# A change to a kernel

A Trainium2 kernel in raw Bass. Each change is traced through the code before it is run; then its result is given, and at the end why.

## The inputs

From the reference program:

~~~python
kernel_name = 'mk_sandwich_d1_jaxref_r4_b61a87'
_drawn_inputs = setup_inputs
def setup_inputs(seed: int=0):
    np.random.seed(seed)
    _w = jnp.asarray
    def _L0_attn_setup():
        import jax, jax.numpy as jnp
        import numpy as np
        N_IN = 256
        KSIZE = 31
        PAD_L = 30
        HEADS = 16
        key = jax.random.key(seed)
        k1, k2 = jax.random.split(key)
        B, T, C = (2, 512, N_IN)
        x = jax.random.normal(k1, (B, T, C), dtype=jnp.float32)
        w_lin = jax.random.normal(k2, (HEADS * KSIZE, C), dtype=jnp.float32) * (1.0 / np.sqrt(C))
        return {'x': x, 'w_lin': w_lin}
    _L0_attn_in = _L0_attn_setup()
    def _L0_ffn_setup():
        import jax, jax.numpy as jnp
        import numpy as np
        HIDDEN = 256
        MOE_FF = 128
        SHARED_FF = 704
        NUM_EXPERTS = 16
        TOP_K = 2
        NORM_TOPK = True
        key = jax.random.key(seed)
        ks = jax.random.split(key, 8)
        s = 0.02
        return {'layer_input': jax.random.normal(ks[0], (1, 512, HIDDEN), dtype=jnp.float32), 'gate_w': jax.random.normal(ks[1], (NUM_EXPERTS, HIDDEN), dtype=jnp.float32) * s, 'w_gate_up': jax.random.normal(ks[2], (NUM_EXPERTS, HIDDEN, 2 * MOE_FF), dtype=jnp.float32) * s, 'w_down': jax.random.normal(ks[3], (NUM_EXPERTS, MOE_FF, HIDDEN), dtype=jnp.float32) * s, 'shared_w_gate': jax.random.normal(ks[4], (SHARED_FF, HIDDEN), dtype=jnp.float32) * s, 'shared_w_up': jax.random.normal(ks[5], (SHARED_FF, HIDDEN), dtype=jnp.float32) * s, 'shared_w_down': jax.random.normal(ks[6], (HIDDEN, SHARED_FF), dtype=jnp.float32) * s, 'shared_gate_w': jax.random.normal(ks[7], (1, HIDDEN), dtype=jnp.float32) * s}
    _L0_ffn_in = _L0_ffn_setup()
    _d = {'L0_attn_x': _L0_attn_in['x'], 'L0_attn_w_lin': _L0_attn_in['w_lin'], 'L0_ffn_gate_w': _L0_ffn_in['gate_w'], 'L0_ffn_w_gate_up': _L0_ffn_in['w_gate_up'], 'L0_ffn_w_down': _L0_ffn_in['w_down'], 'L0_ffn_shared_w_gate': _L0_ffn_in['shared_w_gate'], 'L0_ffn_shared_w_up': _L0_ffn_in['shared_w_up'], 'L0_ffn_shared_w_down': _L0_ffn_in['shared_w_down'], 'L0_ffn_shared_gate_w': _L0_ffn_in['shared_gate_w']}
    _x0 = _d['L0_attn_x']
    _d['L0_attn_x'] = jax.random.normal(jax.random.fold_in(jax.random.key(seed), 1), (4, 2048, 256), dtype=_x0.dtype)
    del _x0
    return _d
def setup_inputs(seed=0):
    import zlib
    import numpy as np
    out = dict(_drawn_inputs(seed))
    spreads = {}
    factors = {}
    for name, (base, spread) in spreads.items():
        noise = np.random.default_rng([zlib.crc32(name.encode()), seed]).standard_normal(out[name].shape)
        drawn = base * np.exp(spread * noise) if base else spread * noise
        out[name] = jnp.asarray(drawn.astype(out[name].dtype))
    for name, factor in factors.items():
        out[name] = (out[name] * factor).astype(out[name].dtype)
    return out
~~~

## The kernel

This version passes the check below. Parts that the changes do not touch are left out, as marked.

~~~python
from contextlib import ExitStack
import concourse.bass as bass
from concourse import mybir
F32 = mybir.dt.float32
F32R = mybir.dt.float32r
BF16 = mybir.dt.bfloat16
U32 = mybir.dt.uint32
I32 = mybir.dt.int32
ALU = mybir.AluOpType
ACT = mybir.ActivationFunctionType
AX = mybir.AxisListType
P = 128
BATCH, SEQ, C = 4, 2048, 256
T = BATCH * SEQ
HEADS, KS, HC = 16, 31, 16
CC = C // P
J = 32
HALVES = 2
NB = T // J // HALVES
NBB = SEQ // J
HS, NG = 4, 4
SLOT_C = C // HS
MW = SLOT_C + HS
CB = 8
NCH = NB // CB
NT = T // P
FF, E, MF = 704, 16, 128
FT = 6
FL = FF - (FT - 1) * P
GW = 18
# ... lines 31 to 38 left out
def build_program(nc, x, xp, wd, gw, wsh, wdn, we, out):
    first_d = nc.dram_tensor("first_stores", [8, P, 4], F32).ap()
    xn_d = nc.dram_tensor("xn_scratch", [BATCH, NBB + 1, J, C], F32).ap()
    yn_d = nc.dram_tensor("yn_scratch", [NT, P, C], F32).ap()
    ynt_d = nc.dram_tensor("ynt_scratch", [NT, P, CC, P], F32).ap()
    x2_d = nc.dram_tensor("x2_scratch", [NT, P, C], F32).ap()
    sh_d = nc.dram_tensor("shared_scratch", [4 * FIRST, P, C], F32).ap()
    yg_d = nc.dram_tensor("expert_rows", [SLOTS, C], F32).ap()
    with ExitStack() as ctx:
        def sb(name, shape, dt=F32):
            return ctx.enter_context(nc.sbuf_tensor(name, shape, dt))
        ident = sb("ident", [P, P])
        ones = sb("ones", [P, P])
        neg_half = sb("neg_half", [P, 4])
        eps = sb("eps", [P, 4])
        logits = sb("logits", [P, NT, GW])
        slots = sb("slots", [P, NT, TOPK], U32)
        share = sb("share", [P, NT, TOPK])
# ... lines 57 to 63 stand in the diff
                 sb("dh", [P, FT, C], F32R), low.put("dl", [P, FT, C], F32R, 4 * CC * 2 * FF)]
        raw = low.put("graw", [P, CC, 2 * FF], F32, 0), low.put("draw", [P, FT, C], F32, 4 * CC * 2 * FF)
        sems = {n: ctx.enter_context(nc.semaphore("sh_" + n)) for n in Shared.SEMS}
        rows = Area(ctx, nc, "rows", 3 * 8192)
# ... lines 68 to 74 stand in the diff
        so = sb("so", [P, 4, C])
        s_kept = ctx.enter_context(nc.semaphore("kept"))
        x_full = ctx.enter_context(nc.semaphore("e_x_full"))
        yo_out = [ctx.enter_context(nc.semaphore(f"e_yo_out{k}")) for k in range(8)]
        xg_in = [ctx.enter_context(nc.semaphore(f"e_xg_in{k}")) for k in range(8)]
        with ExitStack() as inner:
            parts = Area(inner, nc, "expert_parts", 2 * E * 3 * C * 4)
            eh = parts.put("eh", [P, E, 3 * C], F32R, 0)
            el = parts.put("el", [P, E, 3 * C], F32R, E * 3 * C * 4)
            xg = inner.enter_context(nc.sbuf_tensor("xg", [P, 4, C], F32))
            block = ctx.enter_context(nc.Block())
            leave_last = route_and_share(nc, block, sh, sems, we, split, parts, eh, el, xg, xg_in, turned, ynt_d, yn_d, logits, slots, share, shgate, ids,
                            block_expert, ident, ones, top, so, s_kept, sh_d, x_full, pb)
            experts(nc, block, sh, leave_last, sems, eh, el, xg, xg_in, x_full, yo, yo_out, s_kept, ids, first_d, yn_d, yg_d, ident, ones, block_expert, pb)
        shared_and_combine(nc, block, sh, yo_out, sems, split, turned, ynt_d, x2_d, yg_d, s_kept, sh_d, neg_half, eps, slots, share, shgate, out, pb)
class Area:
    def __init__(self, ctx, nc, name, size):
        self.nc, self.start = nc, -(-nc.sbuf_base // 32) * 32
        ctx.enter_context(nc.sbuf_tensor(name, [P, size // 4 + 8], F32))
    def put(self, name, shape, dt, at):
        return self.nc.alloc_sbuf_tensor_at(name, shape, dt, offset=self.start + at)
class TopTwo:
    EARLY = NT - 8
    def __init__(self, nc, logits, sb, s_step):
        self.nc, self.logits, self.s_step, self.steps = nc, logits, s_step, 0
# ... lines 100 to 102 left out
        self.which = sb("which", [P, TOPK, NT])
# ... lines 104 to 108 left out
    def over_experts(t, n):
        return t[:, :, None].to_broadcast([P, n, E])
    def find(self, ve, lo, hi, pick, rest):
        v, n = self.nc.vector, hi - lo
        lg = self.logits[:, lo:hi, 0:E]
        rv = self.rev[:, None, :].to_broadcast([P, n, E])
        for k in range(TOPK):
            src = lg if k == 0 else rest[:]
            best, which = self.best[:, k, lo:hi], self.which[:, k, lo:hi]
            self.done(ve, v.tensor_reduce(best, src, AX.X, ALU.max))
            self.done(ve, v.tensor_tensor(pick[:], src, self.over_experts(best, n), ALU.is_equal))
            self.done(ve, v.tensor_tensor(pick[:], pick[:], rv, ALU.mult))
            self.done(ve, v.tensor_reduce(which, pick[:], AX.X, ALU.max))
# ... lines 122 to 124 left out
def skewed(eng, count, *work):
# ... lines 126 to 129 left out
                f(i + offset, (q + offset) % 2)
    U = 4 if count - lead - lag >= 8 else 2
    turns = (count - lead - lag) // U
    for i in range(-lead, lag):
        step(i, i % 2)
    with eng.Fori(0, turns) as k:
        for u in range(U):
# ... lines 137 to 143 stand in the diff
    with ExitStack() as ctx:
        def sb(name, shape, dt=F32):
            return ctx.enter_context(nc.sbuf_tensor(name, shape, dt))
        def sem(name):
            return ctx.enter_context(nc.semaphore(name))
        taps_low = Area(ctx, nc, "taps_low", 4 * CC * 2 * J * HEADS)
        wraw = taps_low.put("wraw", [P, CC, 2 * J, HEADS], F32, 0)
        wl = taps_low.put("wl", [P, CC, 2 * J, HEADS], F32R, 0)
        wh = rows.put("wh", [P, CC, 2 * J, HEADS], F32R, 0)
        xt = rows.put("xt", [P, 2, 2, C], F32, 8192)
        xn = rows.put("xn", [P, 2, 2, C], F32, 12288)
        xth = rows.put("xth", [P, 2, 2, C], F32R, 16384)
        xtl = rows.put("xtl", [P, 2, 2, C], F32R, 20480)
        st = sb("st", [P, 2, 2, 6])
        mv = sb("mv", [P, 2, 2, 2])
# ... lines 159 to 165 stand in the diff
        mask = sb("mask", [P, 2, J])
        xr = sb("xr", [P, 2, 2, C])
        rs = sb("rs", [P, 2, HEADS])
        av = sb("av", [P, 2, 2, C])
        st2 = sb("st2", [P, 2, 2, 6])
        mv2 = sb("mv2", [P, 2, 4, 2])
        rstd2 = sb("rstd2", [P, 2, 4])
        shift2 = sb("shift2", [P, 2, 4])
        x2 = sb("x2", [P, 2, 2, C])
        st3 = sb("st3", [P, 2, 2, 6])
# ... lines 176 to 182 stand in the diff
        graw, draw = raw
        zero = sb("zero", [P, C])
        names = """ve_passed sp_passed w_in0 w_in1 w_hi w_lo zeros consts ident_ok places_ok gw_in padded
            x_in0 x_in1 st_ok mv_ok var_ok dev_ok norm_ok xn_ok xn_out0 xn_out1
            psx_full xth_ok xtl_ok psl_full mx_ok sub_ok exp_ok pse_full probs_ok
            xs_in0 xs_in1 am_ok pso_full rs_ok av_ok st2_ok mv2_ok var2_ok dev2_ok norm2_ok
            z_ok xr_in0 xr_in1 x2_ok st3_ok mv3_ok yn_ok psy_full ynt_ok psg_full lg_ok
            x2_out0 x2_out1 yn_out0 yn_out1 ynt_out0 ynt_out1 ynt_first0 ynt_first1 g_in g_hi""".split()
# ... lines 191 to 196 stand in the diff
        def flow(taps_step, product_step):
            for i in range(-4, NPR):
                taps_step(0, i)
            for j in range(2):
                taps_step(0, NPR + j)
                product_step(0, j - 2)
            for i in range(NCH - 3):
# ... lines 204 to 207 left out
            for i in range(6, NPR):
                taps_step(1, i)
            for j in range(2):
                taps_step(1, NPR + j)
# ... lines 212 to 218 left out
        def _(sp):
            def load_x(n):
                sp.wait_ge(s["xn_ok"], n * 2 + 2)
                sp.dma_start(xt[:, n % 2], x_blk[n // NPR, :, bass.ds(n % NPR * 2, 2), :]).then_inc(s[f"x_in{n % 2}"], 16)
            def store_xn(n):
                sp.wait_ge(s["xn_ok"], n * 2 + 6)
                for u in range(2):
                    sp.dma_start(xn_d[n // NPR * 2 + u, 1:, bass.ds(n % NPR * 2, 2), :],
                                 xn[64 * u:64 * u + 64, n % 2]).then_inc(s[f"xn_out{n % 2}"], 16)
            def load_xs(n):
# ... lines 229 to 232 left out
                if n % NCH == 0:
                    for k in range(2):
                        wait_apart(sp, s["sp_passed"], s[f"xn_out{k}"], (n // NCH + 1) * (NPR * 16))
                sp.wait_ge(s["pso_full"], n + 1)
                start = n // NCH * (2 * (NBB + 1)) + n % NCH * CB + n % NCH // (NCH // 2)
                for k in range(HS):
                    sp.dma_start(xbd[32 * k:32 * k + 32, q, :, HC * k:HC * k + HC, :].rearrange("p b r g -> p b (r g)"),
                                 xn_rows[bass.ds(start, CB + 1), :, k * SLOT_C:(k + 1) * SLOT_C].rearrange("b j c -> j b c")
                                 ).then_inc(s[f"xs_in{q}"], 16)
            def load_xr(n):
                sp.wait_ge(s["x2_ok"], n * 2 + 2)
                sp.dma_start(xr[:, n % 2], x_nat[bass.ds(n * 2, 2)].rearrange("t p c -> p t c")).then_inc(s[f"xr_in{n % 2}"], 16)
            def store_x2(n):
                sp.wait_ge(s["x2_ok"], n * 2 + 6)
                sp.dma_start(x2_d[bass.ds(n * 2, 2)].rearrange("t p c -> p t c"), x2[:, n % 2]).then_inc(s[f"x2_out{n % 2}"], 16)
            def store_yn(n):
                sp.wait_ge(s["yn_ok"], n * 2 + 6)
                sp.dma_start(yn_d[bass.ds(n * 2, 2)].rearrange("t p c -> p t c"), yn[:, n % 2]).then_inc(s[f"yn_out{n % 2}"], 16)
# ... lines 251 to 254 left out
            def taps_step(h, i):
                at(h, i + 4, load_x)
                at(h, i + 2, store_xn)
                if h == 0 and i == 0:
                    sp.dma_start(gws[:], gw).then_inc(s["gw_in"], 16)
                    sp.wait_ge(s["zeros"], 1)
                    for a in range(BATCH):
                        sp.dma_start(xn_d[a, 0], zero[0:J, 0:C]).then_inc(s["padded"], 16)
            def product_step(h, i):
# ... lines 264 to 268 left out
                if h == 1 and i == 8:
                    sp.wait_ge(s["psl_full"], HALVES * NPR * 2 + 4)
                    for n in range(2):
                        sp.wait_ge(s[f"ynt_first{n}"], 32)
                    for n in range(2):
                        load_turned(sp, sems, turned[0], ynt_d, n)
# ... lines 275 to 279 left out
        def _(po):
            nc.gpsimd.memset(zero[:], 0.0).then_inc(s["zeros"], 1)
            nc.gpsimd.memset(neg_half[:], -0.5).then_inc(s["consts"], 1)
            nc.gpsimd.memset(eps[:], EPS).then_inc(s["consts"], 1)
            nc.gpsimd.memset(ident[:], 0.0).then_inc(s["consts"], 1)
# ... lines 285 to 288 left out
            def places(i):
# ... lines 290 to 293 left out
                if i == 2:
                    nc.gpsimd.memset(ones[:], 1.0).then_inc(s["consts"], 1)
                    nc.gpsimd.memset(mask[:], 1.0).then_inc(s["consts"], 1)
                    nc.gpsimd.iota(top.iota[:], pattern=[[-1, E]], base=E, channel_multiplier=0).then_inc(s["consts"], 1)
                    po.wait_ge(s["consts"], 6)
                    po.wait_ge(s["places_ok"], 2)
                if 3 <= i < 3 + HS:
# ... lines 301 to 304 left out
                    nc.gpsimd.affine_select(out=mask[part, 0], in_=mask[part, 0], compare_op=ALU.is_ge, fill=0.0, base=-2,
                                            pattern=[[-1, J]], channel_multiplier=1).then_inc(s["places_ok"], 1)
                    nc.gpsimd.affine_select(out=mask[part, 1], in_=mask[part, 1], compare_op=ALU.is_ge, fill=0.0, base=0,
                                            pattern=[[1, J]], channel_multiplier=-1).then_inc(s["places_ok"], 1)
                    po.wait_ge(s["places_ok"], 5 + 4 * k)
                    nc.gpsimd.affine_select(out=mask[part, 1], in_=mask[part, 1], compare_op=ALU.is_ge, fill=0.0, base=J - 2,
                                            pattern=[[-1, J]], channel_multiplier=1).then_inc(s["places_ok"], 1)
                    po.wait_ge(s["places_ok"], 6 + 4 * k)
            def scales(n, q, mv_, rstd_, shift_, k, lo, hi):
                w = hi - lo
                nc.gpsimd.tensor_tensor(rstd_[:, q, lo:hi], mv_[:, q, lo:hi, 1], eps[:, 0:w], ALU.add).then_inc(s[f"var{k}_ok"], 1)
                nc.gpsimd.tensor_tensor(shift_[:, q, lo:hi], zero[:, 0:w], mv_[:, q, lo:hi, 0], ALU.subtract).then_inc(s[f"var{k}_ok"], 1)
                po.wait_ge(s[f"var{k}_ok"], n * 2 + 2)
                nc.gpsimd.tensor_tensor(rstd_[:, q, lo:hi], rstd_[:, q, lo:hi], neg_half[:, 0:w], ALU.pow).then_inc(s[f"dev{k}_ok"], 1)
# ... lines 319 to 338 left out
            def taps_step(h, i):
# ... lines 340 to 342 left out
                if h == 0 and 9 <= i < 13:
                    part = slice((i - 9) % 2 * FF, (i - 9) % 2 * FF + FF)
                    po.wait_ge(s["g_hi"], i - 8)
                    nc.gpsimd.tensor_tensor(gl[:, (i - 9) // 2, part], graw[:, (i - 9) // 2, part],
                                            gh[:, (i - 9) // 2, part].bitcast(F32), ALU.subtract)
                if h == 0 and 13 <= i < 16:
                    po.wait_ge(s["g_hi"], i - 8)
                    nc.gpsimd.tensor_tensor(dl[:, 2 * i - 26:2 * i - 24], draw[:, 2 * i - 26:2 * i - 24],
                                            dh[:, 2 * i - 26:2 * i - 24].bitcast(F32), ALU.subtract)
            def product_step(h, i):
                at(h, i - 2, residual)
                if 0 <= i - 1 < NCH + 2:
                    scales23(h, i - 1)
            po.sem_inc(s["x2_ok"], 4)
            flow(taps_step, product_step)
        @block.vector
        def _(ve):
            for name, credit in (("xtl_ok", 2), ("sub_ok", 4), ("av_ok", 4)):
# ... lines 361 to 385 stand in the diff
                for u in range(2):
                    nc.vector.bn_stats(st[:, q, u], xt[:, q, u]).then_inc(s["st_ok"], 1)
                for u in range(2):
                    wait_apart(ve, s["ve_passed"], s["st_ok"], n * 2 + u + 1)
                    nc.vector.bn_aggr(mv[:, q, u], st[:, q, u]).then_inc(s["mv_ok"], 1)
            def masked(n):
                h, i, q = n // NCH, n % NCH, n % 2
                if i == 0:
                    ve.wait_ge(s["probs_ok"], (h + 1) * J)
# ... lines 395 to 397 left out
                for g in range(NG):
                    nc.vector.tensor_tensor(
                        am[:, q, g],
                        probs[:, bass.ds(i * CB, CB), g, None, :].to_broadcast([P, CB, 2, J]),
                        mask[:, None].to_broadcast([P, CB, 2, J]), ALU.mult).then_inc(s["am_ok"], 1)
            def divided(n):
                q = n % 2
                for t in range(2):
                    m = n * 2 + t
                    pv = pso[q][t][:, 0:NG * MW].rearrange("p (g w) -> p g w", g=NG)
                    ve.wait_ge(s["pso_full"], n + 3)
                    nc.vector.reciprocal(rs[:, t].rearrange("p (k g) -> p g k", g=NG),
                                         pv[:, :, SLOT_C:MW]).then_inc(s["rs_ok"], 1)
                    ve.wait_ge(s["rs_ok"], m + 1)
                    nc.vector.tensor_tensor(
                        av[:, q, t].rearrange("p (k g r) -> p g k r", k=HS, g=NG),
                        pv[:, :, 0:SLOT_C].rearrange("p g (k r) -> p g k r", k=HS),
                        rs[:, t].rearrange("p (k g) -> p g k", g=NG)[:, :, :, None].to_broadcast([P, NG, HS, HC]),
# ... lines 416 to 432 left out
            def taps_step(h, i):
# ... lines 434 to 436 left out
                if h == 0 and i == -2:
                    for c in range(CC):
                        ve.wait_ge(s["w_hi"], c + 1)
                        nc.vector.tensor_tensor(wl[:, c], wraw[:, c], wh[:, c].bitcast(F32), ALU.subtract).then_inc(s["w_lo"], 1)
            def product_step(h, i):
# ... lines 442 to 444 left out
                if h == 1 and i == NCH + 1:
                    split_low(nc, ve, sems, *turned, 0)
            flow(taps_step, product_step)
            top.done(ve, nc.vector.tensor_copy(top.rev[:], top.iota[:]))
            ve.wait_ge(s["lg_ok"], top.EARLY + 2)
            top.find(ve, 0, top.EARLY, pick, rest)
        @block.scalar
        def _(act):
            for c in range(CC):
                act.dma_start(wraw[:, c], wd[:, c]).then_inc(s[f"w_in{c}"], 16)
            act.preload_act_table(ACT.Exp)
            for name, credit in (("xn_ok", 4), ("yn_ok", 4), ("lg_ok", 2)):
                act.sem_inc(s[name], credit)
            def weights_high(c):
                act.wait_ge(s[f"w_in{c}"], 16)
                nc.scalar.activation(wh[:, c], wraw[:, c], ACT.Copy).then_inc(s["w_hi"], 1)
            def normal(n):
                q = n % 2
                act.wait_ge(s["norm_ok"], n + 1)
                if n > 1:
                    act.wait_ge(s[f"xn_out{q}"], n // 2 * 32)
                for u in range(2):
# ... lines 467 to 489 stand in the diff
                    act.wait_ge(s["psg_full"], n * 2 + 2)
                    nc.scalar.activation(logits[:, m:m + 1, :], psy[t][:, None, 0:GW], ACT.Copy).then_inc(s["lg_ok"], 1)
            def centred(n):
                q = n % 2
                act.wait_ge(s["norm2_ok"], n // NCH * (NCH + 2) + n % NCH + 1)
                for t in range(2):
# ... lines 496 to 505 left out
            def turned_out(n):
# ... lines 507 to 511 left out
                for t in range(2):
                    act.wait_ge(s["psy_full"], n * 2 + 2)
                    nc.scalar.activation(ynt[:, q, t], psy[t].rearrange("p (c t) -> p c t", c=CC), ACT.Copy
                                         ).then_inc(s["ynt_ok"], 1)
            def taps_step(h, i):
# ... lines 517 to 524 left out
                if h == 0 and 0 <= i < 4:
                    part = slice(i % 2 * FF, i % 2 * FF + FF)
                    act.dma_start(graw[:, i // 2, part], wsh[:, i // 2, part]).then_inc(s["g_in"], 16)
                if h == 0 and 4 <= i < 7:
                    act.dma_start(draw[:, 2 * i - 8:2 * i - 6], wdn[:, 2 * i - 8:2 * i - 6]).then_inc(s["g_in"], 16)
                if h == 0 and i == 8:
                    act.wait_ge(s["g_in"], 7 * 16)
                if h == 0 and 8 <= i < 12:
                    part = slice(i % 2 * FF, i % 2 * FF + FF)
                    nc.scalar.activation(gh[:, i // 2 - 4, part], graw[:, i // 2 - 4, part], ACT.Copy).then_inc(s["g_hi"], 1)
# ... lines 535 to 537 left out
            def product_step(h, i):
# ... lines 539 to 542 left out
                if h == 1 and i == NCH - 2:
                    split_high(nc, act, sems, turned[0], turned[1], 0)
            flow(taps_step, product_step)
        @block.tensor
        def _(pe):
            for name, credit in (("psl_full", 4), ("pse_full", 4), ("pso_full", 2)):
                pe.sem_inc(s[name], credit)
            pe.wait_ge(s["ident_ok"], 1)
            def turn_x(n):
                if n == NPR:
                    pe.wait_ge(s["av_ok"], (NCH - 1) * 2 + 4)
                for u in range(2):
                    m = n * 2 + u
                    pe.wait_ge(s["xn_ok"], m + 5)
                    pe.wait_ge(s["xtl_ok"], n * 2 + 2)
                    for c in range(CC):
                        ins = nc.tensor.transpose(psx[u][:, c * P:(c + 1) * P], xn[:, n % 2, u, c * P:(c + 1) * P], ident[:])
                    ins.then_inc(s["psx_full"], 1)
            def taps(n):
                q = n % 2
                if n == NPR:
                    pe.wait_ge(s["av_ok"], NCH * 2 + 4)
                for u in range(2):
                    m = n * 2 + u
                    pe.wait_ge(s["xtl_ok"], m + 3)
                    pe.wait_ge(s["sub_ok"], m + 1)
                    k = 0
                    for c in range(CC):
                        if n == 0:
                            pe.wait_ge(s["w_lo"], c + 1)
                        for a, w in ((xth, wh), (xth, wl), (xtl, wh)):
                            ins = nc.tensor.matmul(psl[q][u][:], a[:, q, u, c * P:(c + 1) * P],
                                                   w[:, c, bass.ds(31 - (n % NPR * 2 + u), J), :],
                                                   start=(k == 0), stop=(k == 5))
                            k += 1
                    ins.then_inc(s["psl_full"], 1)
            def turn_e(n):
                for u in range(2):
# ... lines 581 to 587 stand in the diff
                pe.wait_ge(s[f"xs_in{q}"], (n // 2 + 1) * 16 * HS)
                pe.wait_ge(s["av_ok"], n * 2 + t + 1)
                for g in range(NG):
                    pe.wait_ge(s["am_ok"], n * NG + g + 1)
                    for side in range(2):
                        for b in range(CB // 2):
                            e = t * (CB // 2) + b
                            ins = nc.tensor.matmul(pso[q][t][J * b:J * b + J, g * MW:(g + 1) * MW],
                                                   am[:, q, g, e, side], xbd[:, q, e + side, :, g],
                                                   start=(g == 0 and side == 0), stop=(g == NG - 1 and side == 1),
# ... lines 598 to 600 left out
            def turn_yn(n):
                for t in range(2):
# ... lines 603 to 605 left out
                    for c in range(CC):
                        ins = nc.tensor.transpose(psy[t][:, c * P:(c + 1) * P], yn[:, n % 2, t, c * P:(c + 1) * P], ident[:])
# ... lines 608 to 632 left out
CHUNKS = T // 512
FIRST = 7
LATER = CHUNKS - FIRST
class Shared:
    SEMS = "yt_in0 yt_in1 yh_ok yl_ok gu_full sg_ok hf_ok hh_ok hl_ok dn_full so_ok e_lo".split()
    def __init__(self, nc, sems, split, turned, ynt_d, shgate, pb):
        self.nc, self.ynt_d, self.shgate, self.pb = nc, ynt_d, shgate, pb
        self.gh, self.gl, self.dh, self.dl = split
        self.yt, self.yh, self.yl = turned
        self.s = sems
# ... lines 643 to 651 left out
    def result(n, t):
        bank = 4 if n < FIRST else 4 + 2 * (n % 2)
# ... lines 654 to 656 left out
    def silu(self, act, n, m):
        f, k = self.size(m), m % 2
        act.wait_ge(self.s["gu_full"], n * FT + m + 1)
        self.nc.scalar.activation(self.sg[0:f, k], self.pb[2 * k][0:f, :], ACT.Silu).then_inc(self.s["sg_ok"], 1)
    def inner_high(self, act, n, m):
        f, k, g = self.size(m), m % 2, (m + FT * n) % 4
        act.wait_ge(self.s["hf_ok"], n * FT + m + 1)
        self.nc.scalar.activation(self.hh[0:f, g], self.hf[0:f, k], ACT.Copy).then_inc(self.s["hh_ok"], 1)
    def leave(self, act, n, to):
        act.wait_ge(self.s["dn_full"], n + 1)
        for t in range(4):
            o, done = to(t)
            bank, part = self.result(n, t)
# ... lines 670 to 700 left out
    def down(self, pe, n, m):
# ... lines 702 to 706 left out
        for t in range(4):
            bank, part = self.result(n, t)
# ... lines 709 to 727 left out
def split_high(nc, act, sems, yt, yh, n):
    act.wait_ge(sems[f"yt_in{n % 2}"], n // 2 * 16 + 16)
    nc.scalar.activation(yh[:, n % 2].rearrange("p c (t n) -> p t c n", t=4), yt[:, n % 2], ACT.Copy).then_inc(sems["yh_ok"], 1)
def split_low(nc, ve, sems, yt, yh, yl, n):
    ve.wait_ge(sems["yh_ok"], n + 1)
    nc.vector.tensor_tensor(yl[:, n % 2].rearrange("p c (t n) -> p t c n", t=4), yt[:, n % 2],
                            yh[:, n % 2].bitcast(F32).rearrange("p c (t n) -> p t c n", t=4),
                            ALU.subtract).then_inc(sems["yl_ok"], 1)
def load_turned(eng, sems, yt, ynt_d, n):
    if n > 1:
        eng.wait_ge(sems["yl_ok"], n - 1)
    eng.dma_start(yt[:, n % 2], ynt_d[n * 4:n * 4 + 4].rearrange("t p c n -> p t c n")).then_inc(sems[f"yt_in{n % 2}"], 16)
# ... lines 740 to 749 left out
def route_and_share(nc, block, sh, sems, we, split, parts, eh, el, xg, xg_in, turned, ynt_d, yn_d, logits, slots, share, shgate, ids,
# ... lines 751 to 754 left out
    with ExitStack() as ctx:
        def sb(name, shape, dt=F32):
            return ctx.enter_context(nc.sbuf_tensor(name, shape, dt))
# ... lines 758 to 786 left out
        both = by_tile("both", half_h, F32R)
# ... lines 788 to 797 left out
        s = {n: ctx.enter_context(nc.semaphore("r_" + n)) for n in names} | {n: sems[n] for n in ("so_ok", "e_lo")}
        @block.sync
        def _(sp):
# ... lines 801 to 804 left out
            for n in range(FIRST):
                for m in range(FT):
                    k = n * FT + m
                    if m == 1:
                        load_turned(sp, sems, turned[0], ynt_d, n + 2)
# ... lines 810 to 817 left out
        def _(po):
# ... lines 819 to 836 left out
            for b in range(4):
                gather_rows(nc, xg[:, b], yn_d, ids, b).then_inc(xg_in[b], 16)
        @block.scalar
        def _(act):
# ... lines 841 to 843 left out
            nc.scalar.activation(below_r[:], below[:], ACT.Copy).then_inc(s["below_ok"], 1)
            def exponents():
                act.preload_act_table(ACT.Exp)
                act.wait_ge(s["gap_ok"], 1)
                nc.scalar.activation(gap[:], gap[:], ACT.Exp).then_inc(s["exp_ok"], 1)
                nc.scalar.activation(zs[:], logits[:, :, E], ACT.Exp, scale=-1.0).then_inc(s["exp_ok"], 1)
# ... lines 850 to 854 left out
            for n in range(FIRST):
                for m in range(FT):
# ... lines 857 to 865 left out
                    if k in COPY_AT:
                        e = COPY_AT[k]
                        act.wait_ge(s[f"e_in{e % 2}"], e // 2 * 16 + 16)
                        nc.scalar.activation(eh[:, e:e + 1], eraw[:, e % 2:e % 2 + 1], ACT.Copy).then_inc(s["e_hi"], 1)
# ... lines 870 to 873 left out
        def _(ve):
# ... lines 875 to 877 left out
            def choose():
                top.find(ve, top.EARLY, NT, pick, rest)
                v.tensor_tensor(gap[:], best[:, 1], best[:, 0], ALU.subtract).then_inc(s["gap_ok"], 1)
            def chosen():
# ... lines 882 to 884 left out
                v.tensor_tensor(both[:], hot[0][:], hot[1][:], ALU.add).then_inc(s["both_ok"], 1)
            def weights():
                ve.wait_ge(s["exp_ok"], 2)
# ... lines 888 to 892 left out
            def counts():
# ... lines 894 to 897 left out
                v.tensor_copy(cs[:, :, half:NT], pb[7][:].rearrange("p (t e) -> p e t", e=E)).then_inc(s["cs_ok"], 1)
# ... lines 899 to 944 left out
            def expert_low(e):
# ... lines 946 to 948 left out
                v.tensor_tensor(el[:, e:e + 1], eraw[:, e % 2:e % 2 + 1], eh[:, e:e + 1].bitcast(F32),
                                ALU.subtract).then_inc(s["e_lo"], 1)
# ... lines 951 to 992 left out
        def _(pe):
            hb = both[:].rearrange("p t e -> p (t e)")
            def sums(of):
                for k in range(2):
                    nc.tensor.matmul(pb[6 + k][:], of[:], hb[:, 512 * k:512 * k + 512], start=True, stop=True).then_inc(s["sums_ok"], 1)
# ... lines 998 to 1005 left out
            def between(n, m):
# ... lines 1007 to 1023 left out
                if k == FIRST * FT - 1:
                    pe.sem_inc(x_full, 8)
                    pe.wait_ge(sems["hf_ok"], FIRST * FT - 1)
# ... lines 1027 to 1033 left out
def experts(nc, block, sh, leave_last, sems, eh, el, xg, xg_in, x_full, yo, yo_out, s_kept, ids, first_d, yn_d, yg_d, ident, ones, block_expert, pb):
    with ExitStack() as ctx:
        def sb(name, shape, dt=F32):
            return ctx.enter_context(nc.sbuf_tensor(name, shape, dt))
        def sem(name):
            return ctx.enter_context(nc.semaphore(name))
# ... lines 1040 to 1050 left out
        px, pg, ph, py = pb[0:2], pb[2:4], pb[4:6], pb[6:8]
# ... lines 1052 to 1062 left out
        def rows(r):
# ... lines 1064 to 1069 left out
        def _(sp):
# ... lines 1071 to 1074 left out
            for k in range(R):
                sp.dma_start(first_d[k], ones[:, 0:4]).then_inc(yo_out[k], 16)
# ... lines 1077 to 1080 left out
        def _(po):
            po.wait_ge(sems["e_lo"], E)
            for b in range(R // 2, NBK):
                if b >= R:
                    po.wait_ge(s["x_full"], b + 1)
                gather_rows(nc, rows(b % R), yn_d, ids, b).then_inc(xg_in[b % R], 16)
        @block.tensor
        def _(pe):
# ... lines 1089 to 1110 left out
            def turn_h(b, r):
                pe.wait_ge(s["hm_ok"], b + 3)
                nc.tensor.transpose(ph[r % 2][:, 0:P], hm[:, r % 2], ident[:]).then_inc(s["ht_full"], 1)
# ... lines 1114 to 1123 left out
            pe.wait_ge(sems["so_ok"], FIRST * 4)
# ... lines 1125 to 1127 left out
        def _(act):
            def x_high(b, r):
                act.wait_ge(s["x_full"], b + 1 + R)
                nc.scalar.activation(xh[:, r % 2], px[r % 2][:, 0:C], ACT.Copy).then_inc(s["xh_ok"], 1)
# ... lines 1132 to 1134 left out
            def h_high(b, r):
                act.wait_ge(s["ht_full"], b + 1)
                nc.scalar.activation(hh[:, r % 2], ph[r % 2][:, 0:P], ACT.Copy).then_inc(s["hh_ok"], 1)
            act.wait_ge(sems["e_lo"], E)
# ... lines 1139 to 1144 left out
        def _(ve):
            for name in ("xl_ok", "hm_ok", "hl_ok", "yo_ok"):
                ve.sem_inc(s[name], 2)
            def x_low(b, r):
                ve.wait_ge(s["xh_ok"], b + 1)
                nc.vector.tensor_tensor(xl[:, r % 2], px[r % 2][:, 0:C], xh[:, r % 2].bitcast(F32), ALU.subtract).then_inc(s["xl_ok"], 1)
# ... lines 1151 to 1153 left out
            def h_low(b, r):
                ve.wait_ge(s["hh_ok"], b + 1)
                nc.vector.tensor_tensor(hl[:, r % 2], ph[r % 2][:, 0:P], hh[:, r % 2].bitcast(F32), ALU.subtract).then_inc(s["hl_ok"], 1)
# ... lines 1157 to 1161 left out
def shared_and_combine(nc, block, sh, yo_out, sems, split, turned, ynt_d, x2_d, yg_d, s_kept, sh_d, neg_half, eps, slots, share, shgate, out, pb):
# ... lines 1163 to 1182 left out
    with ExitStack() as ctx:
        def sb(name, shape, dt=F32):
            return ctx.enter_context(nc.sbuf_tensor(name, shape, dt))
# ... lines 1186 to 1193 left out
        s = {n: ctx.enter_context(nc.semaphore("c_" + n)) for n in names}
# ... lines 1195 to 1197 left out
        def _(sp):
            for i in range(UNITS + 4):
                if i < UNITS:
# ... lines 1201 to 1207 left out
                    sp.dma_start(x2[:, r], x2_d[2 * unit:2 * unit + 2].rearrange("t p c -> p t c")).then_inc(s[f"in{r}"], 16)
# ... lines 1209 to 1243 left out
        def _(act):
# ... lines 1245 to 1255 left out
            for n in range(FIRST, CHUNKS):
                for m in range(FT):
# ... lines 1258 to 1263 left out
                    if m == 3 and n + 2 < CHUNKS:
                        load_turned(act, sems, turned[0], ynt_d, n + 2)
# ... lines 1266 to 1271 left out
        def _(ve):
# ... lines 1273 to 1305 left out
            def last_sums(i):
                r, first = i % R, i * 2 - UNITS * 2 + 4
                ve.wait_ge(sems["dn_full"], CHUNKS)
                for t in range(2):
                    k = 2 * order[i] + t
                    bank, part = sh.result(CHUNKS - 1, first + t)
                    ve.wait_ge(s["s2_ok"], i * 2 + t + 1)
                    nc.vector.scalar_tensor_tensor(ff[:, r, t], pb[bank][:, part], shgate[:, k:k + 1], ff[:, r, t],
# ... lines 1314 to 1328 left out
            for n in range(FIRST, CHUNKS):
                for m in range(FT):
                    sh.gated(ve, n, m)
                    if m == 1 and n + 1 < CHUNKS:
                        sh.split_low(ve, n + 1)
# ... lines 1334 to 1340 left out
                    sh.inner_low(ve, n, m)
# ... lines 1342 to 1348 left out
            for i in (UNITS - 2, UNITS - 1):
                finish(i)
        @block.tensor
        def _(pe):
            sh.products(pe, FIRST, CHUNKS, lambda n, m: None)
def _layouts(i):
    import numpy as np
    taps = i["L0_attn_w_lin"].reshape(HEADS, KS, C)
    ring = np.concatenate([taps, taps[:, KS - 1:]], 1)[:, [(k - 1) % J for k in range(2 * J)]]
    ring = ring.reshape(HEADS, 2 * J, HS, NG, HC).swapaxes(3, 4).reshape(HEADS, 2 * J, C)
    wd = ring.transpose(2, 1, 0).reshape(CC, P, 2 * J, HEADS).transpose(1, 0, 2, 3)
    g = np.concatenate([i["L0_ffn_gate_w"], i["L0_ffn_shared_gate_w"], np.zeros((GW - E - 1, C), "f")], 0)
    gw = g.T.reshape(CC, P, GW).transpose(1, 0, 2)
    gate, up = i["L0_ffn_shared_w_gate"], i["L0_ffn_shared_w_up"]
    rows = [a[m * P:(m + 1) * P] for m in range(FT) for a in (gate, up)]
    wsh = np.concatenate(rows, 0).T.reshape(CC, P, 2 * FF).transpose(1, 0, 2)
    dn = np.concatenate([i["L0_ffn_shared_w_down"].T, i["L0_ffn_shared_w_down"].T[FF - FL:]], 0)
    wdn = dn.reshape(FT, P, C).transpose(1, 0, 2)
    gu = i["L0_ffn_w_gate_up"].reshape(E, CC, P, 2 * MF).transpose(0, 2, 1, 3).reshape(E, P, CC * 2 * MF)
    we = np.concatenate([gu, i["L0_ffn_w_down"]], 2)
    xp = i["L0_attn_x"].reshape(BATCH, SEQ, HS, NG, HC).swapaxes(3, 4).reshape(BATCH, SEQ, C)
    named = dict(x=i["L0_attn_x"], xp=xp, wd=wd, gw=gw, wsh=wsh, wdn=wdn, we=we)
# ... lines 1371 to 1382 left out
~~~

## The check

Each version is built for the chip and then run in the instruction-level simulator with its race detector on. The run must end, and the outputs must be finite and agree with the reference within bounds. A version can fail by a data race, a semaphore race, a deadlock, NaN or inf, wrong values, a read of memory that it has not written, or a refusal by the build. The simulator fills memory that was never written with NaN and refuses most reads of bytes that still belong to an earlier tile.

## Change 1, to the kernel above

~~~diff
--- before.py
+++ after.py
@@ -57,7 +57,8 @@
         shgate = sb("shgate", [P, NT])
         ids = sb("ids", [P, NBK], U32)
         block_expert = sb("block_expert", [1, NBK + 12], I32)
-        pb = [ctx.enter_context(nc.psum_tensor(f"bank{i}", [P, 512], F32)) for i in range(8)]
+        banks = ctx.enter_context(nc.psum_tensor("bank", [P, 8, 512], F32))
+        pb = [banks[:, i] for i in range(8)]
         top = TopTwo(nc, logits, sb, ctx.enter_context(nc.semaphore("top_step")))
         low = Area(ctx, nc, "low_parts", 4 * (CC * 2 * FF + FT * C))
         split = [sb("gh", [P, CC, 2 * FF], F32R), low.put("gl", [P, CC, 2 * FF], F32R, 0),
@@ -68,7 +69,7 @@
         turned = (rows.put("yt", [P, 2, 4, CC, P], F32, 0), rows.put("yh", [P, 2, CC, 512], F32R, 8192),
                   rows.put("yl", [P, 2, CC, 512], F32R, 16384))
         sh = Shared(nc, sems, split, turned, ynt_d, shgate, pb)
-        attention(nc, x, xp, wd, gw, wsh, wdn, split, raw, rows, sems, turned, sh, xn_d, yn_d, ynt_d, x2_d, ident, ones, neg_half, eps, logits, top, pb)
+        attention(nc, x, xp, wd, gw, wsh, wdn, split, raw, rows, sems, turned, sh, xn_d, yn_d, ynt_d, x2_d, ident, ones, neg_half, eps, logits, top, banks, pb)
         work = Area(ctx, nc, "work", 3 * 8192)
         sh.work_in(work)
         yo = work.put("yo", [P, 8, C], F32, 16384)
@@ -137,7 +138,7 @@
             step(k * U + (lag + u), (lag + u) % 2)
     for i in range(lag + U * turns, count + lag):
         step(i, i % 2)
-def attention(nc, x, xp, wd, gw, wsh, wdn, split, raw, rows, sems, turned, sh, xn_d, yn_d, ynt_d, x2_d, ident, ones, neg_half, eps, logits, top, pb):
+def attention(nc, x, xp, wd, gw, wsh, wdn, split, raw, rows, sems, turned, sh, xn_d, yn_d, ynt_d, x2_d, ident, ones, neg_half, eps, logits, top, banks, pb):
     x_blk = xp.rearrange("(h u) (b j) c -> h (u b) j c", h=HALVES, j=J)
     x_nat = x.rearrange("a (n p) c -> (a n) p c", p=P)
     NPR = J // 2
@@ -159,7 +160,7 @@
         rstd = sb("rstd", [P, 2, 2])
         shift = sb("shift", [P, 2, 2])
         mx = sb("mx", [P, 2, 2, HEADS])
-        ew = sb("ew", [P, 2, 2, NG, HS, J])
+        ew = sb("ew", [P, 2, 2, HS, NG, J])
         probs = sb("probs", [P, NB, NG, J])
         xbd = sb("xbd", [P, 2, CB + 1, MW, NG])
         am = sb("am", [P, 2, NG, CB, 2, J])
@@ -176,7 +177,7 @@
         yn = sb("yn", [P, 2, 2, C])
         ynt = sb("ynt", [P, 2, 2, CC, P])
         gws = sb("gws", [P, CC, GW])
-        spare = ew[:].rearrange("p a b g k r -> p (a b g k r)")
+        spare = ew[:].rearrange("p a b k g r -> p (a b k g r)")
         pick = spare[:, 0:top.EARLY * E].rearrange("p (t e) -> p t e", e=E)
         rest = spare[:, top.EARLY * E:2 * top.EARLY * E].rearrange("p (t e) -> p t e", e=E)
         gh, gl, dh, dl = split
@@ -191,6 +192,7 @@
         s = {n: sem(n) for n in names}
         block = ctx.enter_context(nc.Block())
         psx, psl, pse = (pb[0][:, 0:C], pb[0][:, C:2 * C]), (pb[2:4], pb[4:6]), (pb[1], pb[6])
+        psx_pair, psl_pair, pse_pair = pb[0], (banks[:, 2:4], banks[:, 4:6]), banks[:, 1:7:5]
         pso, psy = (pb[0:2], pb[2:4]), (pb[7][:, 0:C], pb[7][:, C:2 * C])
         xn_rows = xn_d.rearrange("a b j c -> (a b) j c")
         PLACES = 2 + 4 * HS
@@ -361,25 +363,21 @@
                 ve.sem_inc(s[name], credit)
             def spread(n):
                 q = n % 2
-                for u in range(2):
-                    m = n * 2 + u
-                    ve.wait_ge(s["psl_full"], m + 5)
-                    nc.vector.tensor_reduce(mx[:, q, u], psl[q][u][:].rearrange("p (r h) -> p h r", r=J), AX.X, ALU.max
-                                            ).then_inc(s["mx_ok"], 1)
-                for u in range(2):
-                    m = n * 2 + u
-                    ve.wait_ge(s["mx_ok"], m + 1)
-                    ve.wait_ge(s["pse_full"], m + 1)
-                    nc.vector.tensor_tensor(
-                        ew[:, q, u].rearrange("p g k r -> p k g r"),
-                        psl[q][u][:].rearrange("p (r k g) -> p k g r", k=HS, g=NG),
-                        mx[:, q, u].rearrange("p (k g) -> p k g", k=HS)[:, :, :, None].to_broadcast([P, HS, NG, J]),
-                        ALU.subtract).then_inc(s["sub_ok"], 1)
+                ve.wait_ge(s["psl_full"], n * 2 + 6)
+                nc.vector.tensor_reduce(mx[:, q], psl_pair[q].rearrange("p u (r h) -> p u h r", r=J), AX.X, ALU.max
+                                        ).then_inc(s["mx_ok"], 1)
+                ve.wait_ge(s["mx_ok"], n + 1)
+                ve.wait_ge(s["pse_full"], n * 2 + 2)
+                nc.vector.tensor_tensor(
+                    ew[:, q].rearrange("p u k g r -> p u (k g) r"),
+                    psl_pair[q].rearrange("p u (r h) -> p u h r", r=J),
+                    mx[:, q][:, :, :, None].to_broadcast([P, 2, HEADS, J]),
+                    ALU.subtract).then_inc(s["sub_ok"], 2)
             def low(n):
-                ve.wait_ge(s["xth_ok"], n * 2 + 2)
-                for u in range(2):
-                    nc.vector.tensor_tensor(xtl[:, n % 2, u], psx[u], xth[:, n % 2, u].bitcast(F32),
-                                            ALU.subtract).then_inc(s["xtl_ok"], 1)
+                ve.wait_ge(s["xth_ok"], n + 1)
+                nc.vector.tensor_tensor(xtl[:, n % 2].rearrange("p u c -> p (u c)"), psx_pair,
+                                        xth[:, n % 2].rearrange("p u c -> p (u c)").bitcast(F32),
+                                        ALU.subtract).then_inc(s["xtl_ok"], 2)
             def moments(n):
                 q = n % 2
                 ve.wait_ge(s[f"x_in{q}"], n // 2 * 16 + 16)
@@ -467,23 +465,18 @@
                     nc.scalar.activation(xn[:, q, u], xt[:, q, u], ACT.Identity,
                                          scale=rstd[:, q, u:u + 1], bias=shift[:, q, u:u + 1]).then_inc(s["xn_ok"], 1)
             def high(n):
-                for u in range(2):
-                    m = n * 2 + u
-                    act.wait_ge(s["psx_full"], n * 2 + 2)
-                    act.wait_ge(s["psl_full"], m + 1)
-                    nc.scalar.activation(xth[:, n % 2, u], psx[u], ACT.Copy).then_inc(s["xth_ok"], 1)
+                act.wait_ge(s["psx_full"], n * 2 + 2)
+                nc.scalar.activation(xth[:, n % 2].rearrange("p u c -> p (u c)"), psx_pair, ACT.Copy).then_inc(s["xth_ok"], 1)
             def exps(n):
-                for u in range(2):
-                    act.wait_ge(s["sub_ok"], n * 2 + u + 5)
-                    nc.scalar.activation(ew[:, n % 2, u], ew[:, n % 2, u], ACT.Exp).then_inc(s["exp_ok"], 1)
+                act.wait_ge(s["sub_ok"], n * 2 + 6)
+                both = ew[:, n % 2].rearrange("p u k g r -> p (u k g r)")
+                nc.scalar.activation(both, both, ACT.Exp).then_inc(s["exp_ok"], 2)
             def keep(n):
                 if n == NPR:
                     act.wait_ge(s["am_ok"], NCH * NG)
-                for u in range(2):
-                    act.wait_ge(s["pse_full"], n * 2 + u + 5)
-                    nc.scalar.activation(probs[:, :, :, bass.ds(n % NPR * 2 + u, 1)].rearrange("p b g j -> p g b j"),
-                                         pse[u][:].rearrange("p (g b j) -> p g b j", g=NG, j=1),
-                                         ACT.Copy).then_inc(s["probs_ok"], 1)
+                act.wait_ge(s["pse_full"], n * 2 + 6)
+                nc.scalar.activation(probs[:, :, :, bass.ds(n % NPR * 2, 2)].rearrange("p b g j -> p g b j"),
+                                     pse_pair.rearrange("p u (g b) -> p g b u", g=NG), ACT.Copy).then_inc(s["probs_ok"], 2)
             def put_logits(n):
                 for t in range(2):
                     m = n * 2 + t
@@ -581,7 +574,7 @@
                     pe.wait_ge(s["exp_ok"], n * 2 + u + 1)
                     for g in range(NG):
                         ins = nc.tensor.transpose(pse[u][:, g * P:(g + 1) * P],
-                                                  ew[:, n % 2, u, g].rearrange("p k r -> p (k r)"), ident[:])
+                                                  ew[:, n % 2, u, :, g], ident[:])
                     ins.then_inc(s["pse_full"], 1)
             def products(n, t):
                 q = n % 2
~~~

### Trace

1. The hunks, in order.
 - One PSUM tensor `bank` of [P, 8, 512] replaces eight; `pb[i]` is `banks[:, i]`.
 - `attention` receives `banks`, at both the call and the signature.
 - `ew` changes from (g, k, r) to (k, g, r), and `spare` flattens it accordingly.
 - New views: `psx_pair` (bank 0), `psl_pair` (banks 2-3 and 4-5), `pse_pair` (`banks[:, 1:7:5]`).
 - `spread` and `low` become one instruction per pair. `mx_ok` rises by 1 per n; `sub_ok` and `xtl_ok` rise by 2.
 - `high`, `exps` and `keep` are paired. `high` loses its `psl_full` wait; `xth_ok` counts n, while `exp_ok` and `probs_ok` rise by 2.
 - `turn_e` reads `ew[:, n % 2, u, :, g]`.

2. PSUM space and banks. 8 x 512 x 4 = 16384 bytes per partition is the whole PSUM, the same as eight banks of 2048. Each `pb[i]` starts on a bank boundary, so a matmul output of at most 512 columns still stays in one bank. Printed users slice an AP as they sliced a tensor, for example `pb[2 * k][0:f, :]` and `pb[6 + k][:]`. The bytes are unchanged.

3. Is `1:7:5` banks 1 and 6? The indices are 1 and 1+5=6; the next would be 11. The shape is [P, 2, 512], matching `pse = (pb[1], pb[6])`. Its later steps stay in the same partition (2560 elements), which suits the partition-from-dim-0 rule of the Trainium skill's "SBUF — State Buffer" page and fits a 16-bit step.

4. Head order. The old source view was `"p (r k g) -> p k g r"`; the new one is `"p u (r h) -> p u h r"`, with h = k*4+g. The output `"p u k g r -> p u (k g) r"` merges adjacent axes of the new `ew`. `mx[:, q]` is [P,2,16], expanded over r to [P,2,16,32]. All three operands are [P,2,16,32], three free dims, as in the former [HS,NG,J]. Only one input is in PSUM. Values land at (u,k,g,r) correctly.

5. Does `turn_e` keep its order? The old input flattened (k r) for fixed g. The new one is [P,4,32] with k step 128 and r step 1, traversed as k then r: 128 columns in the same order. It cannot be flattened to one step, so the operand stays three-dimensional. `taps` already passes a three-dimensional `w[...]` to the PE, but as a matmul's moving operand. How strictly `transpose` checks its input rank is not printed; the element count agrees.

6. `spread` counts. `psl_full` has credit 4.
 - n=0: waits 6, both halves of taps(0). `mx_ok` 1, with the reduce adding 1. `pse_full` 2 is met by credit 4. `sub_ok` goes 4 to 6.
 - n=7: waits 20 = 4+16, so taps(7) is complete. `mx_ok` 8. `pse_full` 16 = 4+12, so turn_e(5), the last reader of `ew[:, 1]`, is done.
 - n=31: psl 68 = 4+64, `pse_full` 64 = turn_e(29).
 Both halves are covered before the single write.

7. Consumers of `sub_ok`. `taps(n)` waits 2n+1 and 2n+2; after spread(n-2) the value is 4+2(n-1)=2n+2. At n=7 the values are 15 and 16, reached at 16. `exps(n)` waits 2n+6, which is spread(n) complete: 6 for n=0, 20 for n=7, 68 for n=31. `exp_ok` has no credit: `turn_e(0)` waits 1 and 2, both met by 2; `turn_e(31)` waits 63 and 64, met by 64.

8. Could the stronger waits form a cycle? spread(n) needs taps(n) and turn_e(n-2). taps(n) needs spread(n-2) and low(n). exps(n) needs spread(n), and turn_e(n) needs exps(n). Each edge goes back in n or along the same chain. The old second half already asked for taps(n) u=1 in the same `spread`, so no later PE work is newly required.

9. `keep`. The wait 2n+6 is turn_e(n) complete, 4+2(n+1). The output is `probs[..., ds(2*(n%16), 2)]`, rearranged to [P,4,128,2]; the source `"p u (g b) -> p g b u"` is [P,4,128,2]. Index j = 2i+u pairs with u, as before. `probs_ok` reaches 32 after n=15, which is `(h + 1) * J` for h=0, and 64 after n=31. The `am_ok` wait of 64 at n=16 remains.

10. `pse` reuse: turn_e(n+1) overwrites banks 1 and 6 after exps(n+1). Whether keep(n) precedes that on ACT sits in left-out lines 517-524, which the change does not touch. Pairing `exp_ok` only delays both halves, so it adds no earlier write.

11. The removed `act.wait_ge(s["psl_full"], m + 1)`. With credit 4 this meant index m-4 was done: taps(n-2), last reader of `xth[:, n % 2, u]`. It also protected `xtl`, through `xth_ok`. For n=2 it asked 5 and 6, taps(0). What replaces it? `psx_full` 2n+2 is turn_x(n). "TensorE: Matmul & The Clock Gate" states that MATMULs start and complete in program order, so a taps(n-2) queued before turn_x(n) is finished.

12. Is it queued before? PE `taps_step` is in left-out lines 608-632. Printed waits on `xtl_ok`: turn_x(n) needs 2n+2, hence low(n-1); taps(n-2) needs only low(n-2). Thus, by `xtl_ok`, taps(n-2) is ready earlier, and a one-step skew (turn_x(n), then taps(n-1)) puts it first. A two-step skew would be legal too and would leave `xth` unprotected. The printed lines do not decide it. At n=16, `turn_x` waits for product 14 (34), which follows the first half's taps in `flow`, so that point closes.

13. Bank 0. `high(n)` reads it after both transposes. `low(n)` waits `xth_ok` n+1: 1, 8, 32 for n=0, 7, 31. `turn_x(n+1)` waits `xtl_ok` 2n+4, which is low(n) done with credit 2. taps(n) waits up to 2n+4, also met. PE, ACT and VectorE accesses are serial.

14. Other banks. `spread` reads banks 2-3 or 4-5 after both writes, and taps(n+2) cannot rewrite them before `sub_ok`. Products in banks 0-3 follow `am_ok`, which follows `probs_ok` 32, after all taps work. taps(16) waits 36 = 4+32, product 15 divided. No simultaneous access to one bank arises from the printed lines.

15. `spare`: 2*2*4*4*32 = 2048 elements; `pick` plus `rest` take 2*56*16 = 1792. The flat storage is unchanged.

16. Weighing. Counts, shapes and indices agree everywhere traced. The riskiest access is `high(n)` writing the whole `xth` slot without `psl_full`; it rests on `act.wait_ge(s["psx_full"], n * 2 + 2)` and PE in-order completion, with the queue position unseen. A race there is the main alternative, and a refusal of the three-dimensional transpose input or of the strided bank view comes next. The forecast is a pass.

Verdict before the run: it passes the check (chance of passing: 77 in 100).

### Result

The version was refused by the build.

~~~text
AssertionError: matmul: the stationary operand (lhsT) lowers to [[2048, 128], [128, 4], [1, 32]], which must be a [K, M] pattern with exactly one free dimension (got 3 dims including the partition dim); slice or rearrange lhsT so its free dims merge (the compiler back end: "RHS AP can only have one free dimension")
  line 201, in flow: taps_step(0, i)
  line 612, in taps_step: at(h, i - 2, turn_e)
  line 219, in at: f(h * 16 + i)
  line 576, in turn_e: ins = nc.tensor.transpose(pse[u][:, g * P:(g + 1) * P],
~~~

## Trying a fix

The message says that the stationary operand of a matmul may have one free dimension, and that `turn_e` passes two: [128, 4] and [1, 32] behind the partition pair [2048, 128]. Trace step 5 found those two dimensions and left the rank rule open. The new `ew` order (k, g, r) puts 4*32 = 128 elements between neighbouring k of one g, so (k r) cannot merge. The repair tried here makes (k r) contiguous again and keeps `spread` at three free dimensions. Restoring (g, k, r) alone would leave the paired output with u, k, g and r. Permuting the heads of `wd` in `_layouts`, so that column g*4+k carries head k*4+g, gives `psl`, `mx` and `ew` one order. The other printed stationary operands, among them the slices of `xn`, `yn` and `am`, have one free dimension.

~~~diff
--- before.py
+++ after.py
@@ -161,5 +161,5 @@
         shift = sb("shift", [P, 2, 2])
         mx = sb("mx", [P, 2, 2, HEADS])
-        ew = sb("ew", [P, 2, 2, HS, NG, J])
+        ew = sb("ew", [P, 2, 2, NG, HS, J])
         probs = sb("probs", [P, NB, NG, J])
         xbd = sb("xbd", [P, 2, CB + 1, MW, NG])
@@ -178,5 +178,5 @@
         ynt = sb("ynt", [P, 2, 2, CC, P])
         gws = sb("gws", [P, CC, GW])
-        spare = ew[:].rearrange("p a b k g r -> p (a b k g r)")
+        spare = ew[:].rearrange("p a b g k r -> p (a b g k r)")
         pick = spare[:, 0:top.EARLY * E].rearrange("p (t e) -> p t e", e=E)
         rest = spare[:, top.EARLY * E:2 * top.EARLY * E].rearrange("p (t e) -> p t e", e=E)
@@ -370,5 +370,5 @@
                 ve.wait_ge(s["pse_full"], n * 2 + 2)
                 nc.vector.tensor_tensor(
-                    ew[:, q].rearrange("p u k g r -> p u (k g) r"),
+                    ew[:, q].rearrange("p u g k r -> p u (g k) r"),
                     psl_pair[q].rearrange("p u (r h) -> p u h r", r=J),
                     mx[:, q][:, :, :, None].to_broadcast([P, 2, HEADS, J]),
@@ -470,5 +470,5 @@
             def exps(n):
                 act.wait_ge(s["sub_ok"], n * 2 + 6)
-                both = ew[:, n % 2].rearrange("p u k g r -> p (u k g r)")
+                both = ew[:, n % 2].rearrange("p u g k r -> p (u g k r)")
                 nc.scalar.activation(both, both, ACT.Exp).then_inc(s["exp_ok"], 2)
             def keep(n):
@@ -575,5 +575,5 @@
                     for g in range(NG):
                         ins = nc.tensor.transpose(pse[u][:, g * P:(g + 1) * P],
-                                                  ew[:, n % 2, u, :, g], ident[:])
+                                                  ew[:, n % 2, u, g].rearrange("p k r -> p (k r)"), ident[:])
                     ins.then_inc(s["pse_full"], 1)
             def products(n, t):
@@ -1347,5 +1347,5 @@
 def _layouts(i):
     import numpy as np
-    taps = i["L0_attn_w_lin"].reshape(HEADS, KS, C)
+    taps = i["L0_attn_w_lin"].reshape(HS, NG, KS, C).swapaxes(0, 1).reshape(HEADS, KS, C)
     ring = np.concatenate([taps, taps[:, KS - 1:]], 1)[:, [(k - 1) % J for k in range(2 * J)]]
     ring = ring.reshape(HEADS, 2 * J, HS, NG, HC).swapaxes(3, 4).reshape(HEADS, 2 * J, C)
~~~

Each `turn_e` input is again 128 adjacent elements in (k, r) order, and `spread` keeps its three free dimensions. Head k*4+g now sits at g*4+k from `wd` through `ew`, so the transposed rows are unchanged, as are all sizes and counts. The new risk is a left-out use of the old head order. The removed `psl_full` wait in `high`, which rests on the unseen place of `turn_x`, could still show a race. A pass is more likely. Chance of passing: 82 in 100.

The patched version passed the check.

The run confirms that the build accepts the one-run operand and that the check finds the outputs right with the permuted heads; the patched version was not run on a chip. The patch cures the fault. It gives up the (k, g, r) order of `ew` and keeps every paired instruction. The heads could instead be reordered in the moving slice of `w` in `taps`, which no run tested. The race feared over `high` did not show.

## Why change 1 failed

The deciding rule comes from the message: a matmul's stationary operand is a [K, M] pattern with exactly one free dimension, and a transpose's data is that operand. Before the change, `ew` was `[P, 2, 2, NG, HS, J]`, and `ew[:, n % 2, u, g].rearrange("p k r -> p (k r)")` gave the transpose one contiguous run. That layout protected `turn_e`.

On a chip. The build refuses this version, so no program exists and nothing reaches a chip.

The trace in hindsight. Step 5 went wrong. It worked out "k step 128 and r step 1" and "It cannot be flattened to one step", then let the operand stand with "How strictly `transpose` checks its input rank is not printed; the element count agrees." The comparison with `w[...]` was no support, since step 5 itself calls that a moving operand.

The Trainium skill, "TensorE: Matmul & The Clock Gate", gives `out = in.T @ identity` against `lhsT.T @ rhs`, which makes the `ew` slice the stationary operand. In the printed code of `attention` before the change, every stationary operand has one free dimension: `a[:, q, u, c * P:(c + 1) * P]`, `am[:, q, g, e, side]`, the slices of `xn` and `yn`, and the `ew` slice with its explicit `(k r)`. The change broke that uniform form.

Step 16 then ranked this refusal below the `xth` race left open in step 12. The patched version also lacks that `psl_full` wait and met no race in the simulator.

To carry over. When a change reorders a buffer that feeds `nc.tensor.transpose` or the stationary side of a matmul, write the slice as step and count pairs and check that its free dimensions merge into one. A moving operand with several free dimensions does not show that a stationary one may have them.
